# A change to a kernel

A Trainium2 kernel in raw Bass. Each change is traced through the code before it is run; then its result is given, and at the end why.

## The inputs

The reference program's inputs, by name, type and shape:

~~~text
x: float32 [100000, 64]
src: int32 [25000]
dst: int32 [25000]
edge_attr_32: float32 [25000, 32]
L0_gnn_W1: float32 [64, 128]
L0_gnn_b1: float32 [128]
L0_gnn_W2: float32 [128, 64]
L0_gnn_b2: float32 [64]
L1_gnn_W1: float32 [5, 64, 128]
L1_gnn_b1: float32 [5, 128]
L1_gnn_W2: float32 [5, 128, 64]
L1_gnn_b2: float32 [5, 64]
L1_gnn_We1: float32 [5, 32, 64]
L1_gnn_be1: float32 [5, 64]
L1_gnn_We2: float32 [5, 64, 64]
L1_gnn_be2: float32 [5, 64]
L1_gnn_res_w: float32 [5]
L1_gnn_dot_scale: float32 [5]
L1_gnn_ln_g: float32 [5, 64]
L1_gnn_ln_b: float32 [5, 64]
~~~

## The kernel

This version passes the check below. Parts that the changes do not touch are left out, as marked.

~~~python
import concourse.bass as bass
from concourse import mybir
from contextlib import ExitStack, contextmanager
fp32 = mybir.dt.float32
i32 = mybir.dt.int32
ALU = mybir.AluOpType
ACT = mybir.ActivationFunctionType
AX = mybir.AxisListType
N = 100000
E = 25000
F = 64
HID = 128
EF = 32
L = 5
# ... lines 15 to 17 left out
P = 128
ET = 8
BE = ET * P
BODIES = -(-E // BE)
EP = BODIES * BE
GRP = BE // 2
TILES = EP // P
HT = TILES // 2
PADV = 131071
FAR = 1 << 20
ROWS = BODIES * P * 2 * ET
NB = 8
FULL = N // (P * NB)
TAIL = (N - FULL * P * NB) // NB
CP = 125
# ... lines 33 to 37 left out
STEPS = L - 1
LEN = [k + k * (k + 1) // 2 for k in range(STEPS + 1)]
BASE = [sum(LEN[1:k]) for k in range(STEPS + 2)]
SLOT = [0] + [(j - 1) * (j + 2) // 2 for j in range(1, STEPS + 2)]
# ... lines 42 to 45 left out
CREDIT = 4
# ... lines 47 to 54 left out
    def at(self, back, skip=0):
        return self.value(("at", back, skip), (self.layer - skip) * self.count + self.i + 1 + CREDIT - back)
    now = property(lambda self: self.at(0))
    prev = property(lambda self: self.at(1))
    older = property(lambda self: self.at(2))
    oldest = property(lambda self: self.at(4))
# ... lines 61 to 64 left out
    def in2(self, m=1, more=0, skip=0):
        uses = (self.layer - skip) * ((self.count + 1 - self.u) // 2) + self.j * 2 + self.c // 2 + 1
        return self.value(("in2", m, more, skip), uses * (16 * m) + 16 * more)
# ... lines 68 to 70 left out
def staged(eng, count, *stages, layer=0):
    top = max(ahead for ahead, _ in stages)
    def beside(c, j, lo, hi):
        bodies = {}
        for ahead, step in stages:
            if lo <= c + ahead < hi:
                if ahead not in bodies:
                    bodies[ahead] = Body(eng, c + ahead, j, count, layer)
                step(bodies[ahead])
    turns = (count - top) // 4
    for c in range(-top, 0):
        beside(c, 0, 0, count)
    with eng.Fori(0, turns) as j:
        for c in range(4):
            beside(c, j, 0, count)
    for c in range(count - 4 * turns):
        beside(c, turns, 0, count - 4 * turns)
def wait_apart(eng, passed, *waits):
    for semaphore, value in waits:
        eng.wait_ge(semaphore, value)
    eng.sem_inc(passed, 1)
def over(ap, width):
    g = ap.shape[1]
    return ap.rearrange("p (g o) -> p g o", o=1).to_broadcast([ap.shape[0], g, width])
def norm_stats(nc, dve, t, s, b, of, g0, g1, np_=P):
    for g in range(g0, g1):
        last = nc.vector.bn_stats(t["st"][0:np_, g, :], of[0:np_, g, :])
# ... lines 98 to 119 left out
def gnn_kernel(nc, x, src, dst, ea, l0w1, l0b1, l0w2, l0b2, w1, b1, w2, b2, we1, be1, we2, be2,
               res_w, dot_scale, ln_g, ln_b, out):
    def dram(name, shape, dt):
# ... lines 123 to 129 stand in the diff
    e_d = dram("e_d", (L * BODIES, P, GRP), fp32)
    flag_d = dram("flag_d", (EP,), fp32)
    st_d = dram("st_d", (2 * BODIES * P, 2 * ET * F), fp32)
    st_rows = st_d.rearrange("a (k f) -> (a k) f", f=F)
    xd_d = dram("xd_d", (BODIES * P, ET * F), fp32)
    ctx = ExitStack()
    with ctx:
        def sb(name, shape, dt=fp32):
            return ctx.enter_context(nc.sbuf_tensor(name, shape, dt))
        def pool_sem(name):
            return ctx.enter_context(nc.semaphore(name))
        ident = sb("ident", [P, P])
        flip = sb("flip", [P, P])
        ones = sb("ones", [P, P])
# ... lines 144 to 168 left out
        dsti = sb("dsti", [P, TILES], i32)
        srci = sb("srci", [P, TILES], i32)
        lasti = sb("lasti", [P, TILES], i32)
        srcf = sb("srcf", [P, TILES])
        natd = sb("natd", [P, TILES], i32)
        rowi = sb("rowi", [P, TILES], i32)
        pidx = sb("pidx", [P, 2, TILES], i32)
        flags = sb("flags", [P, BODIES * GRP])
        PS = [ctx.enter_context(nc.psum_tensor(f"bank{i}", [P, 512], fp32)) for i in range(4)]
        PS45 = ctx.enter_context(nc.psum_tensor("banks45", [P, 1024], fp32))
        PS += [PS45[:, 0:512], PS45[:, 512:1024]]
        PS2 = ctx.enter_context(nc.psum_tensor("banks67", [P, 1024], fp32))
# ... lines 181 to 191 left out
def semaphores(nc, prefix, clear=True):
    mine = []
    with ExitStack() as held:
        def sem(name):
            mine.append(held.enter_context(nc.semaphore(prefix + name)))
            return mine[-1]
        yield sem
        if clear:
            with nc.Block() as block:
                @block.sync
                def _(sp):
                    for k in mine:
# ... lines 204 to 210 stand in the diff
    CH = 640
# ... lines 212 to 218 stand in the diff
        prv = sb("prv", [HT, 2, P], i32)
        gt = sb("gt", [HT, 2 * P])
        gtm = sb("gtm", [HT, 1])
        unsorted_i = sb("unsorted_i", [1, 1], i32)
        allkeys = sb("allkeys", [P, EP], i32)
        edgef = sb("edgef", [P, TILES])
# ... lines 225 to 231 left out
        s_ranki = sb("s_ranki", [P, 1], i32)
        s_listi = sb("s_listi", [P, 1], i32)
        s_srci = sb("s_srci", [P, 1], i32)
# ... lines 235 to 241 stand in the diff
        rows_in = sem("rows_in")
        base_made = sem("base_made")
        dchain = sem("dchain")
        over = sem("over")
# ... lines 246 to 249 left out
        passed = sem("pool_passed")
        ranked = sem("ranked")
        keys_in, tile_in, moved = (v["pool_sem"](k) for k in ("keys_in", "tile_in", "moved"))
        block = ctx.enter_context(nc.Block())
        @block.sync
        def _(sp):
# ... lines 256 to 258 left out
            sp.wait_ge(filled, 1)
            sp.dma_start(dst_d[E + 1:EP + 2].rearrange("(a b) -> a b", a=1), v_pad := padi[0:1, :]).then_inc(padded, 16)
            sp.dma_start(src_d[E + 1:EP + 2].rearrange("(a b) -> a b", a=1), v_pad).then_inc(padded, 16)
            sp.dma_start(dst_d[0:1].rearrange("(a b) -> a b", a=1), prec[:]).then_inc(padded, 16)
            sp.dma_start(src_d[0:1].rearrange("(a b) -> a b", a=1), prec[:]).then_inc(padded, 16)
            sp.wait_ge(copied, 32)
            sp.wait_ge(padded, 64)
            for h in (0, 1):
                sp.dma_start(cur[:, h, :], dst_d[1 + h * EP // 2:1 + (h + 1) * EP // 2].rearrange("(q j) -> q j", j=P)).then_inc(rows_in, 16)
# ... lines 268 to 275 stand in the diff
            load_weights(act, v, v["weights_in"])
        @block.gpsimd
        def _(pool):
            nc.gpsimd.memset(ident[:], 0.0)
            nc.gpsimd.memset(v["flip"][:], 0.0)
            nc.gpsimd.memset(v["ones"][:], 1.0)
            nc.gpsimd.memset(v["tril"][:], 1.0).then_inc(base_made, 1)
            pool.wait_ge(base_made, 1)
            nc.gpsimd.affine_select(out=ident[:], in_=ident[:], compare_op=ALU.not_equal, fill=1.0, base=0,
                                    pattern=[[-1, P]], channel_multiplier=1)
            nc.gpsimd.affine_select(out=v["flip"][:], in_=v["flip"][:], compare_op=ALU.not_equal, fill=1.0, base=1 - P,
                                    pattern=[[1, P]], channel_multiplier=1)
            nc.gpsimd.affine_select(out=v["tril"][:, 1, :], in_=v["tril"][:, 1, :], compare_op=ALU.is_gt, fill=0.0, base=0,
                                    pattern=[[-1, P]], channel_multiplier=1)
            nc.gpsimd.iota(v["spare"][:].rearrange("p (k a) -> p k a", a=2), pattern=[[0, ET // 2], [P, 2]], base=N, channel_multiplier=1,
                           allow_small_or_imprecise_dtypes=True)
            nc.gpsimd.iota(v["rowi"][:].rearrange("p (b t) -> p b t", t=ET), pattern=[[P * 2 * ET, BODIES], [1, ET]],
                           base=ET, channel_multiplier=2 * ET)
# ... lines 294 to 298 left out
            with pool.If(unsorted > 0):
# ... lines 300 to 302 left out
                nc.gpsimd.iota(edgef[:], pattern=[[P, TILES]], base=0, channel_multiplier=1,
                               allow_small_or_imprecise_dtypes=True).then_inc(iotas, 1)
# ... lines 305 to 322 left out
        def _(dve):
            chain = [0]
            def link(ins):
                chain[0] += 1
                ins.then_inc(dchain, 1)
                dve.wait_ge(dchain, chain[0])
            nc.vector.memset(padi[:], PADV)
# ... lines 330 to 336 stand in the diff
            nc.vector.memset(avg[0:F, 0:F], 1.0 / F)
            link(nc.vector.memset(avg[F:P, F:P], 1.0 / F))
            dve.wait_ge(base_made, 2)
            link(nc.vector.tensor_tensor(cen[:], ident[:], avg[:], ALU.subtract))
            dve.wait_ge(rows_in, 64)
            link(nc.vector.tensor_tensor(gt[:], prv[:].rearrange("q h j -> q (h j)"), cur[:].rearrange("q h j -> q (h j)"), ALU.is_gt))
            nc.vector.tensor_reduce(gtm[:], gt[:], AX.X, ALU.max).then_inc(over, 1)
# ... lines 344 to 347 left out
            with dve.If(unsorted > 0):
                dve.wait_ge(keys_in, 16)
                dve.wait_ge(iotas, 1)
                def rank(t, n, np_):
# ... lines 352 to 356 left out
                    with dve.Fori(0, EP // CH) as c:
                        keys = allkeys[0:np_, bass.ds(c * CH, CH)]
# ... lines 359 to 378 left out
        def _(pe):
            pe.wait_ge(over, 1)
            pe.wait_ge(base_made, 2)
            nc.tensor.matmul(PS[0][0:1, 0:1], gtm[:, 0:1], v["onesc"][0:HT, 0:1], start=True, stop=True).then_inc(total, 1)
def load_weights(act, v, weights_in):
# ... lines 384 to 390 left out
    for h in (0, 1):
        half = slice(h * F, (h + 1) * F)
# ... lines 393 to 399 left out
    loads += [(v["w20"][:], v["l0w2"]), (v["b10"][:], v["l0b1"].rearrange("(p o) -> p o", o=1)),
              (wall[:, L - 1, G_C:G_C + F], v["ln_g"][L - 1:L, :].to_broadcast([P, F])),
              (wall[:, L - 1, B_C:B_C + F], v["ln_b"][L - 1:L, :].to_broadcast([P, F]))]
    assert len(loads) == LOADS
    for to, of in loads:
        act.dma_start(to, of, allow_slow_non_contiguous=True).then_inc(weights_in, 16)
def first_sums(nc, v):
# ... lines 407 to 413 stand in the diff
    PS = v["PS"]
    agg_zeroed = v["agg_zeroed"]
    CLEARS = v["CLEARS"]
    with semaphores(nc, "fs_") as sem, ExitStack() as ctx:
        def sb(name, shape, dt=fp32):
            return ctx.enter_context(nc.sbuf_tensor(name, shape, dt))
        raw = {k: sb(f"raw_{k}", [HT, 2, P], i32) for k in ("src", "cur", "prv", "nxt")}
        rowf = {k: sb(f"rowf_{k}", [HT, 2, P]) for k in ("src", "dst", "last", "eq", "flag")}
        half = sb("half", [P, 4, HT])
        crossf = sb("crossf", [1, 1])
        srcbc = sb("srcbc", [P, 2, BE], i32)
# ... lines 425 to 428 left out
        G = sb("fs_G", [P, 2, ET, F])
# ... lines 430 to 436 left out
        first = sb("fs_first", [P, ET])
        rel = sb("fs_rel", [P, ET])
        away = sb("fs_away", [P, ET])
# ... lines 440 to 445 stand in the diff
        dchain = sem("dchain")
        turned = sem("turned")
        lists = sem("lists")
# ... lines 449 to 454 left out
        e_out = [sem(f"e_out{l}") for l in range(L)]
        gathered = [v["pool_sem"](f"gathered{u}") for u in (0, 1)]
        one_added = [v["pool_sem"](f"one_added{k}") for k in range(ET)]
# ... lines 458 to 464 stand in the diff
        we1t = sb("pr_we1t", [F, L, EF])
        A = sb("pr_A", [P, L, P])
        U = sb("pr_U", [P, L, STEPS])
        gcen = sb("pr_gcen", [P, P])
        prod = sb("pr_prod", [F, STEPS * PAIRS])
        uz = sb("pr_uz", [F, NB * (NB + 1) * SROW])
# ... lines 471 to 476 stand in the diff
                last = nc.tensor.transpose(PS[1][0:F, l * EF:(l + 1) * EF], wall[0:EF, l, E1_C:E1_C + F], ident[0:EF, 0:EF])
            last.then_inc(pr_turned, 1)
# ... lines 479 to 489 left out
            for k in range(1, L):
                pe.wait_ge(grown_set, k)
                last_a, step = A[:, k - 1, :], ceng[:, k - 1, :]
# ... lines 493 to 508 left out
        def prepare_dve(dve):
            chain = [0]
            def link(ins):
                chain[0] += 1
                ins.then_inc(pchain, 1)
                dve.wait_ge(pchain, chain[0])
# ... lines 515 to 547 left out
            for k in range(1, L):
# ... lines 549 to 554 left out
                if k > 1:
                    for j in range(1, k):
                        at = BASE[k - 1] + SLOT[j]
# ... lines 558 to 562 left out
                for j in range(1, k + 1):
                    at = (k - 1) * PAIRS + j * (j - 1) // 2
# ... lines 565 to 571 left out
            for j in range(1, STEPS + 1):
                at = BASE[STEPS] + SLOT[j]
# ... lines 574 to 582 left out
            dve.sem_inc(uz_set, 1)
            dve.wait_ge(prods_mm, 1)
            for k in range(1, L):
                for j in range(1, k + 1):
                    at, of = BASE[k] + SLOT[j] + 1, (k - 1) * PAIRS + j * (j - 1) // 2
                    n = j - 1 if j == k else j
                    if n:
                        nc.vector.tensor_scalar(coefc[:, at:at + n], PS[1][:, of:of + n], 1.0 / F, None, ALU.mult)
                    if j == k:
# ... lines 592 to 600 stand in the diff
            return (s[f"e2_{l - 2}"], b.now) if l > 1 else (s[f"e2_{L - 1 - l}"], b.prev)
        block = ctx.enter_context(nc.Block())
        @block.sync
        def _(sp):
            for k in body_sems:
                sp.sem_inc(s[k], CREDIT)
            for h in (0, 1):
                lo, hi = h * EP // 2, (h + 1) * EP // 2
                for k, of, o in (("src", src_d, 1), ("cur", dst_d, 1), ("prv", dst_d, 0)):
                    sp.dma_start(raw[k][:, h, :], of[lo + o:hi + o].rearrange("(q j) -> q j", j=P)).then_inc(raw_in, 16)
            lo, hi = 2, EP // 2 + 2
            sp.dma_start(raw["nxt"][0:HT - 1, 0, :], dst_d[lo:hi - P].rearrange("(q j) -> q j", j=P)).then_inc(raw_in, 16)
            sp.dma_start(raw["nxt"][HT - 1:HT, 0, 0:P - 1], dst_d[hi - P:hi - 1].rearrange("(q j) -> q j", q=1)).then_inc(raw_in, 16)
            sp.dma_start(raw["nxt"][HT - 1:HT, 0, P - 1:P], dst_d[0:1].rearrange("(q j) -> q j", q=1)).then_inc(raw_in, 16)
            sp.dma_start(raw["nxt"][:, 1, :], dst_d[hi:hi + EP // 2].rearrange("(q j) -> q j", j=P)).then_inc(raw_in, 16)
            sp.wait_ge(lists, 1)
            sp.dma_start(flag_d.rearrange("(h q j) -> q h j", h=2, j=P), rowf["flag"][:]).then_inc(flags_out, 16)
            for l in range(L):
                sp.dma_start(e_d[l], junk[:].rearrange("p k m c -> p (k m c)")[:, 0:GRP]).then_inc(e_out[l], 16)
                sp.wait_ge(e_out[l], 16)
# ... lines 621 to 626 stand in the diff
                    sp.dma_start(ean[:, b.u].rearrange("p (k a) f -> p a k f", a=2)[:, a],
                                 ea_d[bass.ds(lo, GRP), :].rearrange("(k p) f -> p k f", p=P)).then_inc(ea_in[b.u], 16)
            def store_e(b):
                for l in range(L):
                    sp.wait_ge(s[f"e2_{l}"], b.now)
                    sp.dma_start(e_d[bass.ds(b.i + l * BODIES, 1)].rearrange("o p c -> (o p) c"), E2[:, l, :]).then_inc(e_out[l], 16)
# ... lines 633 to 635 left out
            fv = flag_d.rearrange("(o a b c) -> o a b c", o=1, a=2, c=GRP)
            for a in (0, 1):
                sp.dma_start(flags[a * F:(a + 1) * F, :].rearrange("p (b c) -> p b c", c=GRP),
                             fv[:, a, :, :].to_broadcast([F, BODIES, GRP])).then_inc(flags_in, 16)
            for l in range(L):
# ... lines 641 to 646 stand in the diff
                pool.wait_ge(s["act_in"], b.oldest)
                nc.gpsimd.tensor_copy(gi[:, b.w, :], natd[:, bass.ds(b.i * ET, ET)]).then_inc(s["copied"], 1)
            def ready(b):
                wait_apart(pool, passed, (s["act_in"], b.older), (s["copied"], b.now))
            def ready_to_add(b):
                pool.wait_ge(agg_zeroed, 16 * CLEARS)
                wait_apart(pool, passed, (s["addrs"], b.now), (s["summed"], b.now))
            def add_one(k):
                def step(b):
                    pool.indirect_dma_start(out=agg_d, out_offset=bass.IndirectOffsetOnAxis(ap=addi[:, b.u, k:k + 1], axis=0),
                                            in_=sums[:, b.u, k, :], in_offset=None, compute_op=ALU.add).then_inc(one_added[k], 16)
                return step
            def gather_one(k):
                def step(b):
                    pool.indirect_dma_start(out=G[:, b.u, k, :], out_offset=None, in_=x,
                                            in_offset=bass.IndirectOffsetOnAxis(ap=gi[:, b.w, k:k + 1], axis=0),
                                            bounds_check=N - 1, oob_is_err=False).then_inc(gathered[b.u], 16)
                return step
            def landed(k):
                def step(b):
                    wait_apart(pool, passed, (one_added[k], b.value("adds", (b.i + 1) * 16)))
                return step
            def all_added(b):
                pool.sem_inc(s["added"], 1)
# ... lines 671 to 675 left out
        def _(act):
# ... lines 677 to 681 left out
            def eat_set(b):
# ... lines 683 to 685 left out
            def rstd(b):
                norm_rstd(nc, act, t, s, b, ET, epsc)
            def e_first(l):
                def step(b):
                    act.wait_ge(s[f"e_up{l}"], b.now)
                    act.wait_ge(*first_free(b, l))
                    nc.scalar.activation(E1[:, l % 4, :], UP[l][:], ACT.Relu, bias=wall[:, l, BIAS_C + 1:BIAS_C + 2], scale=KEEP).then_inc(s[f"e1_{l}"], 1)
                return step
            def e_second(l):
                def step(b):
                    act.wait_ge(s[f"e_down{l}"], b.now)
                    act.wait_ge(e_out[l], b.value(("e_out", l), (b.i + 1) * 16))
                    nc.scalar.activation(E2[:, l, :], DOWN[l][:], ACT.Identity, bias=wall[:, l, BIAS_C + 3:BIAS_C + 4]).then_inc(s[f"e2_{l}"], 1)
                return step
            def back(b):
                act.wait_ge(s["selected"], b.now)
                act.wait_ge(s["added"], b.older)
                nc.scalar.copy(sums[:, b.u].rearrange("p k f -> p (k f)"), PS[4][:]).then_inc(s["summed"], 1)
            staged(act, BODIES, (0, back), (1, eat_set), (1, e_first(0)), (1, e_first(1)), (1, rstd), (1, e_first(2)), (1, e_first(3)),
                   (1, e_second(0)), (1, e_second(1)), (1, e_first(4)), (1, e_second(2)), (1, e_second(3)), (1, e_second(4)))
        @block.vector
        def _(dve):
            chain = [0]
            def link(ins):
                chain[0] += 1
                ins.then_inc(dchain, 1)
                dve.wait_ge(dchain, chain[0])
# ... lines 713 to 715 left out
            nc.vector.tensor_copy(rowf["dst"][:], raw["cur"][:])
# ... lines 717 to 721 left out
            link(nc.vector.scalar_tensor_tensor(rowf["last"][:], rowf["eq"][:], float(FAR), rowf["dst"][:], ALU.mult, ALU.add))
# ... lines 723 to 729 left out
            nc.vector.tensor_copy(half[:].rearrange("p n q -> p (n q)"), PS[3][:, 0:4 * HT]).then_inc(half_set, 1)
            dve.wait_ge(half_mm, 1)
            for n, to in enumerate((srci, dsti, lasti)):
                tv = to[:].rearrange("p (b k a) -> p b a k", b=BODIES, a=2)
                nc.vector.tensor_copy(tv[:, :, 0, :], PS[n][:, 0:HT].rearrange("p (b k) -> p b k", b=BODIES))
# ... lines 735 to 740 stand in the diff
            link(nc.vector.tensor_tensor(rds[:], rd[:, 0, :], rd[:, 1, :], ALU.mult))
            for l in range(L):
                nc.vector.tensor_scalar(wall[:, l, E2_C:E2_C + HID], wall[:, l, E2_C:E2_C + HID], rds[:, l:l + 1], None, ALU.mult)
                last = nc.vector.tensor_scalar(wall[:, l, BIAS_C + 3:BIAS_C + 4], wall[:, l, BIAS_C + 3:BIAS_C + 4], rds[:, l:l + 1], None, ALU.mult)
            link(last)
            dve.sem_inc(scaled, 1)
# ... lines 747 to 749 left out
            def front(b):
# ... lines 751 to 774 left out
                dve.wait_ge(s["added"], b.older)
                nc.vector.tensor_tensor(addi[:, b.u, :], rel[:], spare[:], ALU.add).then_inc(s["addrs"], 1)
                dve.wait_ge(gathered[b.u], b.in2(8))
                norm_stats(nc, dve, t, s, b, G[:, b.u], 0, ET).then_inc(s["stats"], 1)
                norm_moments(nc, dve, t, s, b, ET)
                nc.vector.scalar_tensor_tensor(t["ctr"][:], over(t["tw"][:], F), -0.5, G[:, b.u], ALU.mult, ALU.add).then_inc(s["centred"], 1)
# ... lines 781 to 787 stand in the diff
            for n, k in enumerate(("src", "dst", "last")):
                for h in (0, 1):
                    nc.tensor.transpose(PS[n][:, h * HT:(h + 1) * HT], rowf[k][:, h, :], ident[0:HT, 0:HT])
            for n, k in enumerate(("src", "dst", "last", "flag")):
                nc.tensor.matmul(PS[3][:, n * HT:(n + 1) * HT], rowf[k][:, 1, :], flip[0:HT, P - HT:P], start=True, stop=True)
# ... lines 793 to 799 stand in the diff
            pe.wait_ge(scaled, 1)
            prepare_pe(pe)
            def front(b):
                wait_apart(pe, pe_passed, (ea_in[b.u], b.in2(2)), (s["eat_set"], b.prev))
# ... lines 804 to 809 left out
            def back(b):
# ... lines 811 to 820 left out
            def e_up(ls):
                def step(b):
                    for l in ls:
                        pe.wait_ge(*up_free(b, l))
                    wait_apart(pe, pe_passed, (s["eat_set"], b.now))
                    for l in ls:
                        nc.tensor.matmul(UP[l][:], wall[rows(l), l, E1_C:E1_C + HID], eat[rows(l), b.u, :], start=True, stop=True).then_inc(s[f"e_up{l}"], 1)
                return step
            def e_down(ls):
                def step(b):
                    for l in ls:
                        pe.wait_ge(*down_free(b, l))
                    for l in ls:
                        nc.tensor.matmul(DOWN[l][:], wall[rows(l), l, ES_C:ES_C + HID], eat[rows(l), b.u, :], start=True, stop=False)
                    for l in ls:
# ... lines 836 to 848 stand in the diff
        def sb(name, shape, dt=fp32):
            return ctx.enter_context(nc.sbuf_tensor(name, shape, dt))
        X = sb("fm_X", [P, 4, NB, F])
        A = sb("fm_A", [P, 4, NB, F])
        H = sb("fm_H", [P, NB, F])
        HA = sb("fm_HA", [P, NB, F])
        HT_ = sb("fm_HT", [P, NB // 2 * P])
# ... lines 856 to 873 stand in the diff
            if isinstance(b.i, int) and b.i == FULL:
                return slice(FULL * BN, N), TAIL
            return bass.ds(b.i * BN, BN), P
# ... lines 877 to 879 left out
        def _(sp):
# ... lines 881 to 899 left out
        def _(dve):
            nc.vector.memset(Y[:], 0.0).then_inc(yclear, 1)
            def front(b):
# ... lines 903 to 912 left out
            def add_sums(b):
                n = nparts(b)
                dve.wait_ge(s["act_in"], b.now)
                dve.wait_ge(s["turned"], b.prev)
                nc.vector.tensor_tensor(HA[0:n], H[0:n], A[0:n, b.w], ALU.add).then_inc(s["with_sums"], 1)
            def back(b):
                n = nparts(b)
                dve.wait_ge(s["natural"], b.now)
                dve.wait_ge(y_out[b.u], b.in2())
# ... lines 922 to 957 stand in the diff
            def rstd(b):
                norm_rstd(nc, act, t, s, b, NB, epsc, nparts(b))
            def turned(b):
                n = nparts(b)
                act.wait_ge(s["turned"], b.now)
                act.wait_ge(s["hidden"], b.prev)
                nc.scalar.copy(HT_[:, 0:4 * n], PS[0][:, 0:4 * n]).then_inc(s["turned_set"], 1)
            def back(b):
# ... lines 966 to 977 left out
        def _(pe):
# ... lines 979 to 994 left out
            def back(b):
# ... lines 996 to 1001 left out
            def turn_back(b):
                n = nparts(b)
                pe.wait_ge(s["out_set"], b.now)
                pe.wait_ge(s["sum_set"], b.prev)
                for k in range(NB // 2):
                    last = nc.tensor.transpose(PS[3][0:n, k * 2 * F:(k + 1) * 2 * F], OT[:, k * n:(k + 1) * n], ident[:])
# ... lines 1008 to 1014 stand in the diff
    PS, PS2 = v["PS"], v["PS2"]
    S2 = 2 * ET
    PAIRS = NB // 2
    TERMS = 1 + LEN[STEPS]
    with semaphores(nc, "ly_", clear=False) as sem, ExitStack() as ctx:
        def sb(name, shape, dt=fp32):
            return ctx.enter_context(nc.sbuf_tensor("ly_" + name, shape, dt))
# ... lines 1022 to 1053 left out
        x1_in = [v["pool_sem"](f"x1_in{w}") for w in range(4)]
        xd_out = [sem(f"xd_out{w}") for w in range(4)]
        st_in = [sem(f"st_in{w}") for w in range(4)]
        looked = [v["pool_sem"](f"looked{w}") for w in range(4)]
# ... lines 1058 to 1060 left out
        scattered = [v["pool_sem"](f"scattered{u}") for u in (0, 1)]
# ... lines 1062 to 1074 left out
        passed, pe_passed = sem("pool_passed"), sem("pe_passed")
# ... lines 1076 to 1078 left out
        block = ctx.enter_context(nc.Block())
# ... lines 1080 to 1161 left out
            def look(b):
                wait_apart(pool, passed, (s["idx"], b.now), (st_in[b.w], b.in4(skip=1)))
                for k in range(ET):
                    pool.indirect_dma_start(out=ST[:, b.w, k, :], out_offset=None, in_=st_rows,
                                            in_offset=bass.IndirectOffsetOnAxis(ap=gi[:, b.w, k:k + 1], axis=0),
                                            bounds_check=2 * ROWS - 1, oob_is_err=False).then_inc(looked[b.w], 16)
# ... lines 1168 to 1190 left out
                def step(b):
                    pe.wait_ge(*ready(b))
                    pe.wait_ge(s["xdt"], b.prev)
                    for k in range(ET // 2):
                        last = nc.tensor.transpose(IN[:, k * P:(k + 1) * P],
                                                   ST[:, b.w, 2 * k:2 * k + 2, :].rearrange("p a f -> p (a f)"), ident[:])
                    last.then_inc(s["src_turned"], 1)
# ... lines 1198 to 1231 left out
                def step(b):
                    pe.wait_ge(s["sum"], b.now)
                    pe.wait_ge(*done(b))
                    for k in range(ET // 2):
                        last = nc.tensor.transpose(BACK_DST[:, k * P:(k + 1) * P], XDT[:, b.u, k * P:(k + 1) * P], ident[:])
                    last.then_inc(s["back_dst"], 1)
# ... lines 1238 to 1246 left out
                def step(b):
                    pe.wait_ge(sn["t"], b.now)
                    if q:
                        pe.wait_ge(sn[f"sq{q - 1}"], b.now)
                    else:
                        pe.wait_ge(sn["out"], b.of(-2))
                    for a in (0, 1):
                        last = nc.tensor.matmul(NODE[a][0:CP, 0:LEAD], TT[a * F:(a + 1) * F, b.w, q * CP:(q + 1) * CP],
                                                rhs[a * F:(a + 1) * F, :], start=True, stop=True)
                    last.then_inc(sn[f"pair{q}"], 1)
# ... lines 1257 to 1316 left out
                def step(b):
                    act.wait_ge(s["nb"], b.prev)
                    norm_rstd(nc, act, t1, s, b, G, epsc)
# ... lines 1320 to 1344 left out
                def step(b):
                    act.wait_ge(sn[f"pair{q}"], b.now)
                    act.wait_ge(sn[f"red{(q - 2) % PAIRS}"], b.now if q > 1 else b.prev)
                    nc.scalar.activation(SQ[:, q % 2], NODES[0:CP, :].rearrange("p (a c) -> p a c", a=2)[:, :, 0:LEAD],
                                         ACT.Square).then_inc(sn[f"sq{q}"], 1)
                return step
            def n_s(q):
                def step(b):
                    act.wait_ge(sn[f"v{q}"], b.now)
                    if q:
                        nc.scalar.activation(LV[:], RV[:], ACT.Ln).then_inc(sn[f"ln{q}"], 1)
                    else:
                        nc.scalar.activation(LV[:], RV[:], ACT.Ln, bias=eps2c[0:CP, 0:1]).then_inc(sn[f"ln{q}"], 1)
                    act.wait_ge(sn[f"ln{q}"], b.now)
                    if q == 0:
                        act.wait_ge(sn["coef"], b.oldest)
                    nc.scalar.activation(SS[:, b.w, :, q + 1], LV[:], ACT.Exp, scale=0.5).then_inc(sn[f"s{q}"], 1)
                    if q == L - 1:
                        act.wait_ge(sn["out"], b.older)
                        nc.scalar.activation(AL[:, b.u, :], LV[:], ACT.Exp, scale=-0.5).then_inc(sn["alpha"], 1)
# ... lines 1365 to 1440 left out
                def step(b):
                    moments(t1, s, b, G, P, t1["var"][:, 0:G])
                return step
            def norm_shifts(done, G):
                def step(b):
                    dve.wait_ge(*done(b))
                    shifts(t1, s, b, G)
# ... lines 1448 to 1472 left out
                def step(b):
                    dve.wait_ge(sn[f"sq{q}"], b.now)
                    nc.vector.tensor_reduce(WT[:, b.u, 2 * q:2 * q + 2, :, 0], SQ[:, q % 2].rearrange("p a (l f) -> p a l f", f=F),
                                            AX.X, ALU.add).then_inc(sn[f"red{q}"], 1)
# ... lines 1477 to 1523 left out
_OUTS = [((100000, 64), 'float32')]
# ... lines 1525 to 1540 left out
    got = tuple(r.results[0][f"out_{i}_dram"] for i in range(len(_OUTS)))
    return got[0]
~~~

## The check

Each version is built for the chip and then run in the instruction-level simulator with its race detector on. The run must end, and the outputs must be finite and agree with the reference within bounds. A version can fail by a data race, a semaphore race, a deadlock, NaN or inf, wrong values, a read of memory that it has not written, or a refusal by the build. The simulator fills memory that was never written with NaN and refuses most reads of bytes that still belong to an earlier tile. The race detector takes semaphore waits and drains, with what follows from them, as order. Queue order serves between TensorE's matmuls and transposes, except in the row-tile case below; on another engine it does not order a compute instruction's write after an earlier compute instruction's read, whatever the distance. It also counts as data races, when nothing orders them, two engines on one PSUM bank and 32-partition quadrant, reads included; two matmuls from different row tiles of one tiling mode into one bank and quadrant; and two Pool instructions in which different Q7 cores both read or both write the same 16 partitions, the cores being counted from each operand's start partition. A wait on an engine's compute instruction covers its earlier compute instructions. Most reads of SBUF or PSUM bytes last written under another tensor's name are refused, padding included.

## Change 1, to the kernel above

~~~diff
--- before.py
+++ after.py
@@ -123,7 +123,6 @@
         return nc.dram_tensor(name, shape, dt, kind="Internal").ap()
     agg_d = dram("agg_d", (N + 2 * P, F), fp32)
     x1_d = dram("x1_d", (N, F), fp32)
-    map_d = dram("map_d", (N, 1), i32)
     src_d = dram("src_d", (EP + 2,), i32)
     dst_d = dram("dst_d", (EP + 2,), i32)
     ea_d = dram("ea_d", (EP, EF), fp32)
@@ -204,7 +203,7 @@
                         sp.sem_clear(k)
 def setup_edges(nc, v):
     src, dst, ea = v["src"], v["dst"], v["ea"]
-    src_d, dst_d, ea_d, agg_d, map_d = (v[k] for k in ("src_d", "dst_d", "ea_d", "agg_d", "map_d"))
+    src_d, dst_d, ea_d, agg_d = (v[k] for k in ("src_d", "dst_d", "ea_d", "agg_d"))
     ident, cen, avg, ceng, cenb = (v[k] for k in ("ident", "cen", "avg", "ceng", "cenb"))
     gcol, bcol, wall, wcur, rd, rds = (v[k] for k in ("gcol", "bcol", "wall", "wcur", "rd", "rds"))
     flags, PS, PS2 = v["flags"], v["PS"], v["PS2"]
@@ -212,7 +211,6 @@
     with semaphores(nc, "") as sem, ExitStack() as ctx:
         def sb(name, shape, dt=fp32):
             return ctx.enter_context(nc.sbuf_tensor(name, shape, dt))
-        mapfill = sb("mapfill", [CP, N // CP], i32)
         padi = sb("padi", [1, EP - E + 1], i32)
         prec = sb("prec", [1, 1], i32)
         cur = sb("cur", [HT, 2, P], i32)
@@ -235,7 +233,6 @@
         s_dsti = sb("s_dsti", [P, 1], i32)
         s_ea = sb("s_ea", [P, EF])
         filled = sem("filled")
-        zeroed = sem("zeroed")
         padded = sem("padded")
         copied = sem("copied")
         ea_copied = v["ea_copied"]
@@ -268,8 +265,6 @@
                 sp.dma_start(prv[:, h, :], dst_d[h * EP // 2:(h + 1) * EP // 2].rearrange("(q j) -> q j", j=P)).then_inc(rows_in, 16)
             sp.wait_ge(filled, 2)
             sp.dma_start(ea_d[E:EP, :].rearrange("(a b) f -> a (b f)", a=100), flags[0:100, 0:(EP - E) // 100 * EF]).then_inc(ea_copied, 16)
-            sp.dma_start(map_d.rearrange("(p b) o -> p (b o)", p=CP), mapfill[:]).then_inc(zeroed, 16)
-            sp.wait_ge(zeroed, 16)
         @block.scalar
         def _(act):
             act.wait_ge(wall_clear, 1)
@@ -330,7 +325,6 @@
             link(nc.vector.memset(prec[:], -1))
             dve.sem_inc(filled, 1)
             nc.vector.memset(wall[:], 0.0).then_inc(wall_clear, 1)
-            nc.vector.memset(mapfill[:], FAR)
             nc.vector.memset(flags[:, 0:v["ZEROS"]], 0.0)
             link(nc.vector.memset(avg[:], 0.0))
             dve.sem_inc(filled, 1)
@@ -407,7 +401,7 @@
     x, agg_d, src_d, dst_d, ea_d, e_d, flag_d = (v[k] for k in ("x", "agg_d", "src_d", "dst_d", "ea_d", "e_d", "flag_d"))
     ident, tril, spare, epsc, flags = (v[k] for k in ("ident", "tril", "spare", "epsc", "flags"))
     cen, ceng, cenb, gcol, bcol, wall, wcur, rd, rds = (v[k] for k in ("cen", "ceng", "cenb", "gcol", "bcol", "wall", "wcur", "rd", "rds"))
-    dsti, srci, lasti, srcf, natd = (v[k] for k in ("dsti", "srci", "lasti", "srcf", "natd"))
+    dsti, srci, lasti, srcf, natd, rowi, pidx = (v[k] for k in ("dsti", "srci", "lasti", "srcf", "natd", "rowi", "pidx"))
     flip, ones, crossc = (v[k] for k in ("flip", "ones", "crossc"))
     rhs, rcross, rlast, wrow, coefc = (v[k] for k in ("rhs", "rcross", "rlast", "wrow", "coefc"))
     PAIRS = STEPS * (STEPS + 1) // 2
@@ -440,6 +434,33 @@
         addi = sb("fs_addi", [P, 2, ET], i32)
         gi = sb("fs_gi", [P, 4, ET], i32)
         t = norm_tiles(sb, ET, "fs")
+        KC = P + 1
+        keys = sb("se_keys", [HT, 2, KC])
+        dstb = sb("se_dstb", [HT, 1])
+        neg_last = sb("se_neg_last", [HT, 1])
+        steps_a = sb("se_steps_a", [HT, HT])
+        steps_b = sb("se_steps_b", [HT, HT + 1])
+        only_last = sb("se_only_last", [HT, HT + 1])
+        to_all = sb("se_to_all", [HT, P])
+        rowb = sb("se_rowb", [1, 2, HT])
+        diff_a = sb("se_diff_a", [HT, KC])
+        diff_b = sb("se_diff_b", [HT + 1, KC])
+        from_a = sb("se_from_a", [HT, 1])
+        from_b = sb("se_from_b", [HT + 1, 1])
+        last_a = sb("se_last_a", [P, 1])
+        places = sb("se_places", [P, P])
+        sign = sb("se_sign", [P, TILES])
+        signed = sb("se_signed", [P, TILES])
+        sp_now = sb("se_now", [P, ET])
+        over_a = sb("se_over_a", [HT, BE])
+        over_b = sb("se_over_b", [HT + 1, BE])
+        hit = sb("se_hit", [P, ET, P])
+        WS = sb("se_WS", [P, TILES])
+        BA = sb("se_BA", [P, TILES])
+        okall = sb("se_okall", [P, TILES])
+        nat = sb("se_nat", [P, TILES])
+        turned_b = sb("se_turned_b", [HT, P])
+        ROUNDS = ((0, 3), (3, 6), (6, 8))
         raw_in = sem("raw_in")
         half_mm = sem("half_mm")
         half_set = sem("half_set")
@@ -458,7 +479,8 @@
         g_clear = sem("g_clear")
         E_SEMS = tuple(f"{k}{l}" for l in range(L) for k in ("e_up", "e1_", "e_down", "e2_"))
         body_sems = NORM_SEMS + ("sc_set", "eqs", "cnts", "oks", "firsts", "rels", "addrs", "act_in", "selected", "summed",
-                                 "ea_turned", "eat_set", "copied", "added") + E_SEMS
+                                 "ea_turned", "eat_set", "copied", "added", "over", "sp_set") + E_SEMS + tuple(
+                                     f"{k}{r}" for r in range(3) for k in ("search", "hits", "found"))
         s = {k: sem(k) for k in body_sems}
         passed, pe_passed = sem("pool_passed"), sem("pe_passed")
         w1t = sb("pr_w1t", [P, L, F])
@@ -471,6 +493,8 @@
         pr_turned, turned_set, short_mm, grown, grown_set = (sem(k) for k in ("pr_turned", "turned_set", "short_mm", "grown", "grown_set"))
         gi_set, last_mm, prod_set, prods_mm, uz_set, wrow_mm = (sem(k) for k in ("gi_set", "last_mm", "prod_set", "prods_mm", "uz_set", "wrow_mm"))
         scaled, prepared, pchain = sem("scaled"), sem("prepared"), sem("pchain")
+        places_set, bases_set, keys_mm, keys_set, diff_mm, ends_mm, ends_set, back_mm = (sem(k) for k in (
+            "places_set", "bases_set", "keys_mm", "keys_set", "diff_mm", "ends_mm", "ends_set", "back_mm"))
         def prepare_pe(pe):
             for l in range(L):
                 nc.tensor.transpose(PS[0][:, l * F:(l + 1) * F], wall[0:F, l, W1_C:W1_C + HID], ident[0:F, 0:F])
@@ -592,9 +616,10 @@
                         nc.vector.tensor_scalar(coefc[:, at + n:at + n + 1], PS[1][:, of + n:of + n + 1], 1.0 / F, EPS, ALU.mult, ALU.add)
             dve.wait_ge(wrow_mm, 1)
             nc.vector.tensor_copy(wrow[:], PS[4][0:NB * SROW, :]).then_inc(prepared, 1)
-        UP, DOWN = (PS[0], PS[1], v["PS2"][:, 0:GRP], v["PS2"][:, GRP:2 * GRP], PS[0]), (PS[2], PS[5], PS[2], PS[5], PS[2])
+        UP, DOWN = (PS[0], PS[1], PS[0], PS[1], PS[0]), (PS[2], PS[5], PS[2], PS[5], PS[2])
+        FIND = (v["PS2"][:, 0:GRP], v["PS2"][:, GRP:2 * GRP], v["PS2"][:, 0:GRP])
         def up_free(b, l):
-            return (s["e1_0"], b.now) if l == 4 else (s[f"e1_{4 if l == 0 else l}"], b.prev)
+            return (s[f"e1_{l - 2}"], b.now) if l > 1 else (s[f"e1_{L - 1 - l}"], b.prev)
         def first_free(b, l):
             return (s["e_down0"], b.now) if l == 4 else (s[f"e_down{4 if l == 0 else l}"], b.prev)
         def down_free(b, l):
@@ -621,6 +646,7 @@
             sp.wait_ge(ea_copied, 32)
             def load(b):
                 sp.wait_ge(s["eqs"], b.older)
+                sp.wait_ge(s["over"], b.older)
                 sp.dma_start(srcbc[:, b.u, :], src_d[bass.ds(b.i * BE + 1, BE)].rearrange("(o e) -> o e", o=1).to_broadcast([P, BE])).then_inc(src_in[b.u], 16)
                 sp.wait_ge(s["ea_turned"], b.older)
                 for a, lo in ((0, b.i * GRP), (1, EP - GRP - b.i * GRP)):
@@ -641,6 +667,8 @@
                 sp.wait_ge(e_out[l], 16 * (BODIES + 1))
         @block.gpsimd
         def _(pool):
+            nc.gpsimd.iota(places[:], pattern=[[2 * ET, P]], base=2 * ET, channel_multiplier=0,
+                           allow_small_or_imprecise_dtypes=True).then_inc(places_set, 1)
             pool.wait_ge(lists, 1)
             pool.wait_ge(g_clear, 1)
             def next_idx(b):
@@ -735,6 +763,36 @@
                 nc.vector.tensor_copy(tv[:, :, 1, :], PS[5][:, n * HT:(n + 1) * HT].rearrange("p (b k) -> p b k", b=BODIES))
             nc.vector.tensor_copy(rowf["flag"][:, 1, :], PS[5][0:HT, 3 * HT:3 * HT + P]).then_inc(lists, 1)
             dve.wait_ge(lists, 1)
+            nc.vector.tensor_copy(keys[:, 0, 0:P], rowf["last"][:, 0, :])
+            nc.vector.tensor_copy(keys[:, 1, 0:P], PS[4][0:HT, P:2 * P])
+            nc.vector.tensor_copy(dstb[:], PS[4][0:HT, 2 * P:2 * P + 1])
+            nc.vector.tensor_scalar(neg_last[:], rowf["dst"][:, 0, P - 1:P], -1.0, None, ALU.mult)
+            nc.vector.memset(only_last[:], 0.0)
+            nc.vector.memset(steps_b[:], 0.0)
+            nc.vector.tensor_copy(to_all[:], ident[0:HT, HT - 1:HT].to_broadcast([HT, P]))
+            nc.vector.tensor_copy(steps_a[:, 0:1], ident[0:HT, 0:1])
+            link(nc.vector.tensor_tensor(steps_a[:, 1:HT], ident[0:HT, 1:HT], ident[0:HT, 0:HT - 1], ALU.subtract))
+            nc.vector.tensor_copy(steps_b[:, 1:HT], steps_a[:, 1:HT])
+            nc.vector.tensor_scalar(steps_b[:, HT:HT + 1], ident[0:HT, HT - 1:HT], -1.0, None, ALU.mult)
+            nc.vector.tensor_scalar(only_last[:, HT:HT + 1], ident[0:HT, HT - 1:HT], -1.0, None, ALU.mult)
+            rows_first = rowi[0:1, :].rearrange("p (b k a) -> p a b k", b=BODIES, a=2)
+            nc.vector.tensor_scalar(rowb[:, 0, :].rearrange("p (b k) -> p b k", b=BODIES), rows_first[:, 0], -2.0 * ET, None, ALU.add)
+            nc.vector.tensor_scalar(rowb[:, 1, :].rearrange("p (b k) -> p b k", b=BODIES), rows_first[:, 1], -1.0, 2.0 * ET, ALU.mult, ALU.add).then_inc(bases_set, 1)
+            dve.wait_ge(keys_mm, 1)
+            for a in (0, 1):
+                last = nc.vector.tensor_copy(keys[:, a, P:KC], PS[4][0:HT, 3 * P + a:3 * P + a + 1])
+            last.then_inc(keys_set, 1)
+            nc.vector.tensor_scalar(from_a[:], rowf["dst"][:, 0, 0:1], -1.0, None, ALU.add)
+            link(nc.vector.tensor_scalar(okall[:], srcf[:], float(N), None, ALU.is_lt))
+            nc.vector.memset(from_a[0:1, :], -1.0)
+            dve.wait_ge(diff_mm, 1)
+            nc.vector.tensor_copy(diff_a[:], PS[0][0:HT, 0:KC])
+            nc.vector.tensor_copy(diff_b[:], PS[1][0:HT + 1, 0:KC])
+            nc.vector.tensor_copy(from_b[:], PS[2][0:HT + 1, 0:1])
+            link(nc.vector.tensor_copy(last_a[:], PS[3][:, 0:1]))
+            dve.sem_inc(ends_set, 1)
+            link(nc.vector.tensor_scalar(sign[:], srcf[:], last_a[:, 0:1], -2.0, ALU.is_gt, ALU.mult))
+            link(nc.vector.scalar_tensor_tensor(signed[:], sign[:], 1.0, srcf[:], ALU.add, ALU.mult))
             dve.wait_ge(weights_in, 16 * LOADS)
             for l in range(L):
                 nc.vector.tensor_scalar(ceng[:, l, :], cen[:], gcol[:, l:l + 1], None, ALU.mult)
@@ -781,7 +839,40 @@
                 dve.wait_ge(s["centred"], b.now)
                 dve.wait_ge(s["rstd"], b.now)
                 nc.vector.scalar_tensor_tensor(H[:], t["ctr"][:], 0.0, over(t["rs"][:], F), ALU.max, ALU.mult).then_inc(s["act_in"], 1)
-            staged(dve, BODIES, (1, front))
+            def passed_tiles(b):
+                nc.vector.tensor_copy(sp_now[:], signed[:, bass.ds(b.i * ET, ET)]).then_inc(s["sp_set"], 1)
+                dve.wait_ge(s["search2"], b.prev)
+                nc.vector.tensor_scalar(over_a[:], srcbc[0:HT, b.u, :], from_a[:, 0:1], None, ALU.is_gt)
+                nc.vector.tensor_scalar(over_b[:], srcbc[0:HT + 1, b.u, :], from_b[:, 0:1], None, ALU.is_gt).then_inc(s["over"], 1)
+            def find(r):
+                lo, hi = ROUNDS[r]
+                def step(b):
+                    got = FIND[r][:, 0:(hi - lo) * KC].rearrange("p (k c) -> p k c", c=KC)
+                    dve.wait_ge(s["sp_set"], b.now)
+                    dve.wait_ge(s[f"search{r}"], b.now)
+                    for k in range(lo, hi):
+                        last = nc.vector.scalar_tensor_tensor(hit[:, k, :], got[:, k - lo, 0:P], sp_now[:, k:k + 1], places[:], ALU.is_equal, ALU.mult)
+                    last.then_inc(s[f"hits{r}"], 1)
+                    nc.vector.tensor_copy(BA[:, bass.ds(b.i * ET + lo, hi - lo)], got[:, :, P]).then_inc(s[f"found{r}"], 1)
+                    dve.wait_ge(s[f"hits{r}"], b.now)
+                    nc.vector.tensor_reduce(WS[:, bass.ds(b.i * ET + lo, hi - lo)], hit[:, lo:hi, :], AX.X, ALU.add)
+                return step
+            dve.wait_ge(places_set, 1)
+            staged(dve, BODIES, (0, find(0)), (1, front), (0, find(1)), (0, find(2)), (1, passed_tiles))
+            dve.wait_ge(s["found2"], BODIES + CREDIT)
+            link(nc.vector.tensor_tensor(BA[:], BA[:], WS[:], ALU.add))
+            link(nc.vector.scalar_tensor_tensor(okall[:], WS[:], 0.0, okall[:], ALU.is_gt, ALU.mult))
+            link(nc.vector.scalar_tensor_tensor(BA[:], BA[:], -float(FAR), okall[:], ALU.add, ALU.mult))
+            link(nc.vector.tensor_scalar(nat[:].rearrange("p (b a k) -> p b a k", b=BODIES, a=2), BA[:].rearrange("p (b k a) -> p b a k", b=BODIES, a=2),
+                                         float(FAR), None, ALU.add))
+            dve.sem_inc(ends_set, 1)
+            to = pidx[:, 0, :].rearrange("p (b k a) -> p b a k", b=BODIES, a=2)
+            nc.vector.tensor_copy(to[:, :, 0, :], nat[:, 0:HT].rearrange("p (b k) -> p b k", b=BODIES))
+            dve.wait_ge(back_mm, 1)
+            link(nc.vector.tensor_copy(turned_b[:], PS[0][0:HT, 0:P]))
+            dve.sem_inc(ends_set, 1)
+            dve.wait_ge(back_mm, 2)
+            nc.vector.tensor_copy(to[:, :, 1, :], PS[1][:, 0:HT].rearrange("p (b k) -> p b k", b=BODIES))
         @block.tensor
         def _(pe):
             pe.wait_ge(dchain, 2)
@@ -793,7 +884,21 @@
             nc.tensor.matmul(PS[4][:, 0:1], ones[0:1, :], crossf[:], start=True, stop=True).then_inc(turned, 1)
             pe.wait_ge(half_set, 1)
             nc.tensor.matmul(PS[5][:, 0:3 * HT], flip[:], half[:, 0:3, :].rearrange("p n q -> p (n q)"), start=True, stop=True)
+            nc.tensor.matmul(PS[4][0:HT, P:2 * P], half[:, 2, :], flip[:], start=True, stop=True)
+            nc.tensor.matmul(PS[4][0:HT, 2 * P:3 * P], half[:, 1, :], flip[:], start=True, stop=True)
             nc.tensor.matmul(PS[5][0:HT, 3 * HT:3 * HT + P], half[:, 3, :], flip[:], start=True, stop=True).then_inc(half_mm, 1)
+            pe.wait_ge(bases_set, 1)
+            for a in (0, 1):
+                last = nc.tensor.matmul(PS[4][0:HT, 3 * P + a:3 * P + a + 1], rowb[0:1, a, :], ones[0:1, 0:1], start=True, stop=True)
+            last.then_inc(keys_mm, 1)
+            pe.wait_ge(keys_set, 1)
+            nc.tensor.matmul(PS[0][0:HT, 0:KC], steps_a[:], keys[:, 0, :], start=True, stop=True)
+            nc.tensor.matmul(PS[1][0:HT + 1, 0:KC], steps_b[:], keys[:, 1, :], start=True, stop=False)
+            nc.tensor.matmul(PS[1][0:HT + 1, 0:KC], only_last[:], keys[:, 0, :], start=False, stop=True)
+            nc.tensor.matmul(PS[2][0:HT + 1, 0:1], ident[0:HT, 0:HT + 1], dstb[:], start=True, stop=False)
+            nc.tensor.matmul(PS[2][0:HT + 1, 0:1], only_last[:], neg_last[:], start=False, stop=True)
+            nc.tensor.matmul(PS[3][:, 0:1], to_all[:], rowf["dst"][:, 0, P - 1:P], start=True, stop=True).then_inc(diff_mm, 1)
+            pe.wait_ge(ends_set, 1)
             pe.wait_ge(weights_in, 16 * LOADS)
             pe.wait_ge(lists, 1)
             nc.tensor.matmul(PS[5][:, 0:L], cen[:], bcol[:], start=True, stop=True).then_inc(cenb_mm, 1)
@@ -836,13 +941,28 @@
                         pe.wait_ge(s[f"e1_{l}"], b.now)
                         nc.tensor.matmul(DOWN[l][:], wall[:, l, E2_C:E2_C + HID], E1[:, l % 4, :], start=False, stop=True).then_inc(s[f"e_down{l}"], 1)
                 return step
+            def search(r):
+                lo, hi = ROUNDS[r]
+                def step(b):
+                    pe.wait_ge(*((s["found0"], b.now) if r == 2 else (s["found1"], b.prev) if r else (s["found2"], b.prev)))
+                    wait_apart(pe, pe_passed, (s["over"], b.now))
+                    for k in range(lo, hi):
+                        at, of = FIND[r][:, (k - lo) * KC:(k - lo + 1) * KC], (k % 2) * GRP + (k // 2) * P
+                        nc.tensor.matmul(at, over_a[:, of:of + P], diff_a[:], start=True, stop=False)
+                        last = nc.tensor.matmul(at, over_b[:, of:of + P], diff_b[:], start=False, stop=True)
+                    last.then_inc(s[f"search{r}"], 1)
+                return step
             pe.wait_ge(prepared, 1)
-            staged(pe, BODIES, (0, back), (1, front), (1, e_up((0, 1))), (1, e_up((2, 3))), (1, e_down((0, 1))), (1, e_up((4,))),
-                   (1, e_down((2, 3))), (1, e_down((4,))))
+            staged(pe, BODIES, (0, back), (1, front), (1, e_up((0, 1))), (0, search(0)), (1, e_up((2, 3))), (0, search(1)), (1, e_down((0, 1))), (1, e_up((4,))),
+                   (0, search(2)), (1, e_down((2, 3))), (1, e_down((4,))))
+            pe.wait_ge(ends_set, 2)
+            nc.tensor.matmul(PS[0][0:HT, 0:P], nat[:, HT:TILES], flip[:], start=True, stop=True).then_inc(back_mm, 1)
+            pe.wait_ge(ends_set, 3)
+            nc.tensor.matmul(PS[1][:, 0:HT], turned_b[:], flip[0:HT, P - HT:P], start=True, stop=True).then_inc(back_mm, 1)
 def first_mlp(nc, v):
-    x, agg_d, map_d, x1_d = (v[k] for k in ("x", "agg_d", "map_d", "x1_d"))
+    x, agg_d, x1_d = (v[k] for k in ("x", "agg_d", "x1_d"))
     ident, epsc, w10, w20, b10, b20 = (v[k] for k in ("ident", "epsc", "w10", "w20", "b10", "b20"))
-    srci, lasti, rowi, pidx, PS, PS2 = (v[k] for k in ("srci", "lasti", "rowi", "pidx", "PS", "PS2"))
+    PS, PS2 = v["PS"], v["PS2"]
     BN = P * NB
     BLK = FULL + 1
     with semaphores(nc, "fm_") as sem, ExitStack() as ctx:
@@ -856,18 +976,11 @@
         OT = sb("fm_OT", [P, 512])
         R = sb("fm_R", [P, 2, 512])
         Y = sb("fm_Y", [P, 2, NB, F])
-        pi = sb("fm_pi", [P, 4, ET], i32)
-        pv = sb("fm_pv", [P, 4, ET], i32)
         t = norm_tiles(sb, NB, "fm")
         x_in = [sem(f"x_in{w}") for w in range(4)]
         y_out = [sem("y_out0"), sem("y_out1")]
-        mapped = [v["pool_sem"](f"mapped{u}") for u in (0, 1)]
-        looked = [v["pool_sem"](f"fm_looked{u}") for u in (0, 1)]
         body_sems = NORM_SEMS + ("act_in", "with_sums", "turned", "turned_set", "hidden", "hidden_set", "mlp", "out_set", "natural", "sum_set")
         s = {k: sem(k) for k in body_sems}
-        map_sems = ("map_idx", "map_sent", "look_idx", "looked_set")
-        s |= {k: sem(k) for k in map_sems}
-        passed = sem("pool_passed")
         yclear = sem("yclear")
         block = ctx.enter_context(nc.Block())
         def rows(b):
@@ -922,36 +1035,6 @@
                 nc.vector.tensor_tensor(Y[0:n, b.u].rearrange("p g f -> p (g f)"), PS[3][0:n, :],
                                         X[0:n, b.w].rearrange("p g f -> p (g f)"), ALU.add).then_inc(s["sum_set"], 1)
             staged(dve, BLK, (2, front), (2, relu_norm), (2, add_sums), (0, back))
-        @block.gpsimd
-        def _(pool):
-            def next_row(b):
-                pool.wait_ge(s["map_sent"], b.oldest)
-                nc.gpsimd.tensor_copy(pi[:, b.w, :], lasti[:, bass.ds(b.i * ET, ET)])
-                nc.gpsimd.tensor_copy(pv[:, b.w, :], rowi[:, bass.ds(b.i * ET, ET)]).then_inc(s["map_idx"], 1)
-            def fill_map(b):
-                wait_apart(pool, passed, (s["map_idx"], b.now))
-                for k in range(ET):
-                    pool.indirect_dma_start(out=map_d, out_offset=bass.IndirectOffsetOnAxis(ap=pi[:, b.w, k:k + 1], axis=0),
-                                            in_=pv[:, b.w, k:k + 1], in_offset=None,
-                                            bounds_check=N - 1, oob_is_err=False).then_inc(mapped[b.u], 16)
-            def filled(b):
-                pool.wait_ge(mapped[b.u], b.in2(ET))
-                pool.sem_inc(s["map_sent"], 1)
-            def next_look(b):
-                pool.wait_ge(s["looked_set"], b.oldest)
-                nc.gpsimd.tensor_copy(pi[:, b.w, :], srci[:, bass.ds(b.i * ET, ET)])
-                nc.gpsimd.memset(pv[:, b.w, :], FAR).then_inc(s["look_idx"], 1)
-            def look(b):
-                wait_apart(pool, passed, (s["look_idx"], b.now))
-                for k in range(ET):
-                    pool.indirect_dma_start(out=pv[:, b.w, k:k + 1], out_offset=None, in_=map_d,
-                                            in_offset=bass.IndirectOffsetOnAxis(ap=pi[:, b.w, k:k + 1], axis=0),
-                                            bounds_check=N - 1, oob_is_err=False).then_inc(looked[b.u], 16)
-            def found(b):
-                pool.wait_ge(looked[b.u], b.in2(ET))
-                nc.gpsimd.tensor_copy(pidx[:, 0, bass.ds(b.i * ET, ET)], pv[:, b.w, :]).then_inc(s["looked_set"], 1)
-            staged(pool, BODIES, (2, next_row), (1, fill_map), (0, filled))
-            staged(pool, BODIES, (2, next_look), (1, look), (0, found))
         @block.scalar
         def _(act):
             nc.scalar.preload_act_table_set(ACT_SET)
@@ -1008,7 +1091,7 @@
                 last.then_inc(s["natural"], 1)
             staged(pe, BLK, (1, turn), (0, back), (1, up), (0, turn_back))
 def layers(nc, v):
-    x1_d, map_d, st_d, st_rows, xd_d, e_d, out = (v[k] for k in ("x1_d", "map_d", "st_d", "st_rows", "xd_d", "e_d", "out"))
+    x1_d, st_d, st_rows, xd_d, e_d, out = (v[k] for k in ("x1_d", "st_d", "st_rows", "xd_d", "e_d", "out"))
     ident, epsc, eps2c, crossc = (v[k] for k in ("ident", "epsc", "eps2c", "crossc"))
     wall, wcur, flags, srci, dsti, lasti, pidx = (v[k] for k in ("wall", "wcur", "flags", "srci", "dsti", "lasti", "pidx"))
     rhs, rcross, rlast, wrow, coefc = (v[k] for k in ("rhs", "rcross", "rlast", "wrow", "coefc"))
~~~

### Trace

1. Hunks in order.
- `map_d`, `mapfill`, `zeroed` and their fill go, as does the unpack of `map_d`.
- `first_sums` unpacks `rowi` and `pidx`. It gains the `se_*` tiles, `ROUNDS`, KC = 129, the body semaphores `over`, `sp_set`, `search0..2`, `hits0..2`, `found0..2`, and eight one-shot semaphores.
- `UP` shrinks to PS[0]/PS[1]. `FIND` takes the two banks of PS2. `up_free` changes.
- SP `load` waits also on `over`. Pool makes `places`.
- DVE gains key preparation, `passed_tiles`, `find` and a tail that writes `pidx`. PE gains key matmuls, `search` and two turning matmuls.
- `first_mlp` loses its Pool block and tiles. `layers` drops `map_d`.

2. Removed map. `map_d` was used by the fill, `fill_map`, `look` and two unpack lists, and all of these go. `mapped`, `fm_looked` and `map_sems` had their waits only in the deleted Pool block. `filled` keeps two increments, and its waits for 1 and 2 stand. `pidx[:, 0]` now gets its bytes from the DVE tail, under the same tensor name, in an earlier block.

3. Key arithmetic. BODIES = 25, EP = 25600, TILES = 200, HT = 100. `flip[0:HT, P-HT:P]` has ones where i + j = 99, so `half[p,n,q]` is row 99-q of the second half. Multiplying by `flip` reverses the columns too, so `keys[:,1]` is the second half reversed. `diff_a` telescopes to `keys[J]` of the last row whose first dst is at most src.
For src above the last dst of half 0, row 100 of `diff_b` subtracts `keys_b[99]` and `keys_a[99]`, leaving `-keys_b[M-1]`. The factor -2, plus 1, in `signed` gives -src to match. `places` is 16 + 16c, and the base column is 8 + 2048b + t - 16. The sum is 8 + 2048b + t + 16p, equal to `rowi`. No match gives WS = 0 and then FAR.
A run in half 1 needs its "last" to mean first in array order. The lines that compute `eq` are left out. The loads of `prv` and `nxt`, with -1 after half 0, fit that meaning.

4. One-shot PSUM order. PE writes PS[4] columns 128..383 after `half_set` and columns 384, 385 after `bases_set`, whose DVE instruction follows the reads of `PS[4][0:HT, P:2 * P]`. PS[0..3] are rewritten after `keys_set`, later than the DVE list reads. DVE copies out after `diff_mm`, and `ends_set` 1 holds PE before `cenb` and `prepare_pe`. The accumulating pairs in PS[1] and PS[2] are consecutive in each bank. Whether the PS[4] column 0 reader precedes `half_set` is not printed.

5. Operands. `rowb[0:1, a, :]` with `ones[0:1, 0:1]` is K = 1, M = 100. `ident[0:HT, 0:HT+1]` is 100 x 101. Three results of 129 fill 387 of 512 columns, within one bank. `find` reads one PSUM tensor, `got`; `places` and the scalar lie in SBUF. All these are legal. Pool touches only SBUF for `places`.

6. Can the loop deadlock? Credit is 4. Body 0 `passed_tiles` waits `search2` prev = 4, which is met. PE order in a turn: back(b), front(b+1), e_up 0/1, search0(b), e_up 2/3, search1(b), e_down 0/1, e_up 4, search2(b), e_down 2/3, e_down 4. e_up 2/3 needs `e1_0` and `e1_1`, which ACT issues before `rstd`. e_up 4 needs `e1_2`, after `rstd(b+1)`, which needs DVE front(b+1), which needs find0(b), which needs search0(b), already issued. search2(b) needs `found0` now, from find0. No cycle appears in the printed lines.

7. Banks in the loop. search0(b) writes bank 6 after `found2` of b-1; that increment is on the copy after the hit reads. search1 follows `found1` prev on bank 7. search2 rewrites bank 6 after `found0` now. PS[0] goes l = 0, 2, 4 through `e1_0`, `e1_2` and `e1_4` prev; PS[1] goes through `e1_1` and `e1_3` prev. All of these are closed.

8. DVE reuse. Is `sp_now` rewritten over pending reads? Each `find` waits on its own `hits`, so those reads are complete before `passed_tiles(b+1)` writes. Is `hit` rewritten under the reduce? For a middle body, say 12, reduce 2 precedes the copy that raises `sp_set` for body 13, and find0(13) waits on that `sp_set`. That wait covers the reduce. `over_a` and `over_b` wait for `search2` prev, and `srcbc` is held by SP's wait on `over`.

9. Last trip, b = 24. turns = (25 - 1)//4 = 6, and the final `beside` has one turn. Its ahead-1 stages are out of range, so DVE issues find0, find1 and find2 only. find2(24) ends:
`nc.vector.tensor_copy(BA[...]...).then_inc(s[f"found{r}"], 1)`
`dve.wait_ge(s[f"hits{r}"], b.now)`
`nc.vector.tensor_reduce(WS[:, ...], hit[:, lo:hi, :], AX.X, ALU.add)`
The reduce writes WS columns 198..199 and raises nothing. The next lines are `dve.wait_ge(s["found2"], BODIES + CREDIT)` and `link(nc.vector.tensor_tensor(BA[:], BA[:], WS[:], ALU.add))`. `found2` reaches 29 on the BA copy, which stands before the reduce, so that wait does not cover the reduce.

10. Does anything else order it? In turns 0..23 the following `sp_set` copy covered reduce 2; at b = 24 `passed_tiles` does not run. No DVE instruction, drain or counted wait stands between the reduce and the read of WS[:, 198:200]. The Trainium skill's VectorE page says the drain between ops does not make a same-engine read-after-write safe, and that the tail of a just-written tile is read stale without a semaphore or an intervening op. The read lands on exactly those last columns. The `link` comes only after the addition. This is an unordered write and read.

11. The tail after it. `okall`, `BA` and `nat` are each linked. `ends_set` 2 and 3 release the turning matmuls. PE's earlier waits on `e1_4` and `e1_3` free PS[0] and PS[1]. `back_mm` 1 and 2 are ordered through `ends_set` 3. No second fault appears.

12. Weighing. The arithmetic, banks and loop semaphores close on the printed lines. The SBUF total cannot be formed. The one open place is the last WS reduce against the BA addition, present on every schedule since both are fixed neighbours on DVE. The forecast is a data race on `se_WS`; the remaining doubt is whether the detector lets DVE queue order serve for a read after a write.

Verdict before the run: it fails with a data race (chance of passing: 20 in 100).

### Result

The version failed with a data race.

~~~text
RaceCondition: Single-core race (core 0)
READ(se_WS) without proper synchronization with prior op WRITE(se_WS) which is DVE instruction #1723, but this READ is only synchronized with DVE instructions through #1722.
Prior Instruction I-2494 : DVE TensorReduce wait:S[fs_hits2]>=29 out=[dt.float32@se_WS_set+198:[[200, 128], [1, 2]]] in=[dt.float32@se_hit_set+768:[[1024, 128], [128, 2], [1, 128]]] op=AluOpType.add axis=AxisListType.X 
Current Instruction I-2496 : DVE TensorTensor wait:S[fs_found2]>=29 out=[dt.float32@se_BA_set:[[200, 128], [1, 200]]] in=[dt.float32@se_BA_set:[[200, 128], [1, 200]], dt.float32@se_WS_set:[[200, 128], [1, 200]]] op=AluOpType.add  update:S[fs_dchain]++1
~~~

## Trying a fix

Steps 9 and 10 found this. Current instruction I-2496 is the `BA` addition, covered only through #1722, the copy that raises `fs_found2` to 29. Prior I-2494, DVE #1723, is the final `WS` reduce after it. The reduce has to be counted; moving the `found` increment onto it supplies that without another semaphore.

~~~diff
--- before.py
+++ after.py
@@ -854,7 +854,7 @@
                         last = nc.vector.scalar_tensor_tensor(hit[:, k, :], got[:, k - lo, 0:P], sp_now[:, k:k + 1], places[:], ALU.is_equal, ALU.mult)
                     last.then_inc(s[f"hits{r}"], 1)
-                    nc.vector.tensor_copy(BA[:, bass.ds(b.i * ET + lo, hi - lo)], got[:, :, P]).then_inc(s[f"found{r}"], 1)
+                    nc.vector.tensor_copy(BA[:, bass.ds(b.i * ET + lo, hi - lo)], got[:, :, P])
                     dve.wait_ge(s[f"hits{r}"], b.now)
-                    nc.vector.tensor_reduce(WS[:, bass.ds(b.i * ET + lo, hi - lo)], hit[:, lo:hi, :], AX.X, ALU.add)
+                    nc.vector.tensor_reduce(WS[:, bass.ds(b.i * ET + lo, hi - lo)], hit[:, lo:hi, :], AX.X, ALU.add).then_inc(s[f"found{r}"], 1)
                 return step
             dve.wait_ge(places_set, 1)
~~~

The existing wait for `found2` at 29 now covers the last reduce and the earlier `BA` copy. Each round still raises `found` once, so the counts stay, and PE still waits past both PSUM reads. The reduce needs only `hits`, raised earlier on DVE, so no cycle is added. No space changes. What remains is a fault hidden behind the first, in the tail or in the left-out lines; that seems unlikely. Chance of passing: 86 in 100.

The patched version passed the check.

The run confirms that the addition is ordered once `found2` counts the reduce; the patched version was not run on a chip. The patch cures the fault. It also orders more than the fault needs: PE waits on `found` to reuse the `FIND` banks, and is now held past the reduce as well, which touches no PSUM. A semaphore of the reduce's own, waited on after `staged`, would keep the earlier release.

## Why change 1 failed

VectorE queue order, with the pipeline flush after each op, does not order a read after a write: among compute instructions the check lets queue order serve only between TensorE's matmuls and transposes, and the Trainium skill's VectorE page says that the flush does not make such a read safe. In bodies 0 to 23 the next `sp_set` copy and the wait on it covered this reduce. Chip effect is unclear: the page measured a copy reading a fresh tail directly, whereas this addition streams 198 columns before the two at risk.

The trace in hindsight. The forecast was right, and steps 9 and 10 decided it. False in step 10: "The read lands on exactly those last columns"; the read covers all 200 columns of `se_WS`, with 198 and 199 reached last, so the page's measured tail case is not quite this one. Also there: "In turns 0..23"; there are six turns and a remainder, and bodies 0..23 are meant. Step 2 miscounts: the diff takes `map_d` out of three unpack lists, in `setup_edges`, `first_mlp` and `layers`, not two; nothing rests on it. Step 12's doubt, whether the detector lets DVE queue order serve, is settled: it does not. Step 3 rested on left-out `eq` lines, and step 4 left the PS[4] column 0 reader open; the patched version changes neither and passed, so neither fails the check.

To carry over. When a result is accumulated on VectorE across a pipelined loop and read after it, check that a wait or drain before the read, with what follows from it, covers the instruction that wrote the last slice: a wait on that instruction or on a later compute instruction of the same engine does, one on an instruction issued before it, as here, does not, since the next trip that covered it is missing on the last.
